# A change to a kernel

A Trainium2 kernel in Tile for eight cores. Each change is traced through the code before it is run; then its result is given, and at the end why.

## The reference

~~~python
import numpy as np
import jax
import jax.numpy as jnp
def _softmax(x, axis=-1):
    return jax.nn.softmax(x, axis=axis)
def _gelu(x):
    return jax.nn.gelu(x, approximate=True)
def _silu(x):
    return jax.nn.silu(x)
def _sigmoid(x):
    return jax.nn.sigmoid(x)
def _layernorm(x, axis=-1, eps=1e-05):
    m = jnp.mean(x, axis=axis, keepdims=True)
    v = jnp.var(x, axis=axis, keepdims=True)
    return (x - m) / jnp.sqrt(v + eps)
def _scatter_add(tgt, idx, src, axis=0):
    return tgt.at[idx].add(src)
def _segment_sum(src, seg, n):
    return jax.ops.segment_sum(src, seg, n)
kernel_name = 'mk_rec_standalone_d1_rec_r8_7edb0b'
def setup_float32(seed: int=0):
    np.random.seed(seed)
    _w = jnp.asarray
    def _rec_inputs():
        import jax
        import jax.numpy as jnp
        _rk = jax.random.key(0)
        r_x = -0.000520686 + 1.00062 * jax.random.normal(jax.random.fold_in(_rk, 1), (512, 2, 1024), jnp.float32)
        return r_x
    r_x = _rec_inputs()
    def _L0_rec_setup():
        import jax, jax.numpy as jnp
        import numpy as np
        B, L, D, F = (1024, 2, 1024, 4096)
        key = jax.random.key(0)
        k1, k2, k3 = jax.random.split(key, 3)
        scale = 1.0 / np.sqrt(D)
        x = jax.random.normal(k1, (B, L, D), dtype=jnp.float32)
        W_enc = jax.random.normal(k2, (L, D, F), dtype=jnp.float32) * scale
        b_enc = jnp.zeros((F,), dtype=jnp.float32)
        W_dec = jax.random.normal(k3, (L, F, D), dtype=jnp.float32) * scale
        b_dec = jnp.zeros((L, D), dtype=jnp.float32)
        return {'x': x, 'W_enc': W_enc, 'b_enc': b_enc, 'W_dec': W_dec, 'b_dec': b_dec}
    _L0_rec_all = _L0_rec_setup()
    _L0_rec_in = {k: v for k, v in _L0_rec_all.items() if k in ('W_enc', 'b_enc', 'W_dec', 'b_dec')}
    del _L0_rec_all
    return {'r_x': r_x, 'L0_rec_W_enc': _L0_rec_in['W_enc'], 'L0_rec_b_enc': _L0_rec_in['b_enc'], 'L0_rec_W_dec': _L0_rec_in['W_dec'], 'L0_rec_b_dec': _L0_rec_in['b_dec']}
def reference_float32(r_x, L0_rec_W_enc, L0_rec_b_enc, L0_rec_W_dec, L0_rec_b_dec):
    import jax
    import jax.numpy as jnp
    def _L0_rec_ref(x, W_enc, b_enc, W_dec, b_dec):
        import jax, jax.numpy as jnp
        import numpy as np
        B, L, D, F = (1024, 2, 1024, 4096)
        f = jax.nn.relu(jnp.einsum('bld,ldf->bf', x, W_enc) + b_enc)
        x_hat = jnp.einsum('bf,lfd->bld', f, W_dec) + b_dec
        return x_hat
    y = _L0_rec_ref(r_x, L0_rec_W_enc, L0_rec_b_enc, L0_rec_W_dec, L0_rec_b_dec)
    return y
_drawn_inputs = setup_float32
def setup_float32(seed=0):
    import zlib
    import numpy as np
    out = dict(_drawn_inputs(seed))
    spreads = {'L0_rec_b_enc': (0.0, 0.1), 'L0_rec_b_dec': (0.0, 0.1)}
    factors = {}
    for name, (base, spread) in spreads.items():
        noise = np.random.default_rng([zlib.crc32(name.encode()), seed]).standard_normal(out[name].shape)
        drawn = base * np.exp(spread * noise) if base else spread * noise
        out[name] = jnp.asarray(drawn.astype(out[name].dtype))
    for name, factor in factors.items():
        out[name] = (out[name] * factor).astype(out[name].dtype)
    return out
def setup_inputs():
    return {k: jnp.asarray(v).astype(jnp.bfloat16) for k, v in setup_float32(0).items()}
def reference(**inputs):
    out = reference_float32(**{k: v.astype(jnp.float32) for k, v in inputs.items()})
    return jax.tree.map(lambda v: v.astype(jnp.bfloat16), out)
~~~

## The kernel

This version passes the check below.

~~~python
from concourse import mybir
from concourse.libnrt import PhysicalAddress, logical_to_physical_core_id, get_dma_mask_from_physical
BF = mybir.dt.bfloat16
F32 = mybir.dt.float32
RELU = mybir.ActivationFunctionType.Relu
def input_shard_spec():
    c8 = ("core_a", "core_b", "hbm")
    return {
        "L0_rec_W_enc": (None, None, c8),
        "L0_rec_b_enc": (c8,),
        "L0_rec_W_dec": (None, None, c8),
        "L0_rec_b_dec": (None, c8),
    }
def first8(mask):
    bits = [i for i in range(16) if mask >> i & 1]
    assert len(bits) >= 8
    return sum(1 << i for i in bits[:8])
def kernel(tc, ins, outs):
    nc = tc.nc
    x = ins["r_x"].rearrange("b l d -> b (l d)")
    we = ins["L0_rec_W_enc"].rearrange("l d f -> (l d) f")
    be = ins["L0_rec_b_enc"]
    wd = ins["L0_rec_W_dec"].rearrange("l (r p c j) d -> c p (l r) (j d)", r=8, p=128, j=2)
    bd = ins["L0_rec_b_dec"]
    out = outs[0].rearrange("(t p) l d -> p t l d", p=128)
    with tc.sbuf_pool(name="sb", bufs=1) as sb, tc.psum_pool(name="ps", bufs=1) as ps:
        dummy = sb.tile([128, 512], BF, name="dummy")
        bes = sb.tile([128, 4], BF, name="bes")
        bef = sb.tile([128, 4], F32, name="bef")
        bds = sb.tile([128, 2, 128], BF, name="bds")
        fT = [[sb.tile([128, 256], BF, name=f"fT{h}_{j}") for j in range(4)] for h in range(2)]
        fA = [[sb.tile([128, 8, 256], BF, name=f"fA{h}_{j}") for j in range(4)] for h in range(2)]
        ORDER = [(0, 0), (1, 0), (0, 1), (1, 1), (2, 0), (3, 0), (2, 1), (3, 1)]
        o01 = sb.tile([128, 2, 8, 128], BF, name="o01")
        oA = [[o01[:, t] if t < 2 and l == 0 else sb.tile([128, 4 if t >= 2 and (t, l) != (3, 0) else 8, 128], BF, name=f"oA{t}_{l}")[:]
               for l in range(2)] for t in range(4)]
        part = [sb.tile([128, 2, 128], F32, name=f"part{t}") for t in range(4)]
        oL = {i: sb.tile([128, 4, 128], BF, name=f"oL{i}") for i in (4, 6, 7)}
        wds = [sb.tile([128, 2, 8, 2, 128], BF, name=f"wds{c}") for c in range(2)]
        pe = [[ps.tile([128, 256], F32, name=f"pe{h}_{j}") for j in range(4)] for h in range(2)]
        xT, W = {}, {}
        with tc.manual_schedule():
            nc.vector.memset(dummy[:], 0.0)
            def load_x(k0, nk, h0, nh):
                t = sb.tile([128, nk, 256 * nh], BF, name=f"xT{k0}_{h0}")
                nc.sync.dma_start_transpose(out=t[:], in_=x[256 * h0:256 * (h0 + nh), 128 * k0:128 * (k0 + nk)])
                for i in range(nk):
                    for h in range(nh):
                        xT[k0 + i, h0 + h] = t[:, i, 256 * h:256 * h + 256]
            def load_w(eng, k0, nk):
                t = sb.tile([128, nk, 512], BF, name=f"W{k0}")
                eng.dma_start(out=t[:], in_=we[k0 * 128:(k0 + nk) * 128, :].rearrange("(i p) f -> p i f", i=nk))
                for i in range(nk):
                    W[k0 + i] = t[:, i, :]
            def load_wd(eng, c, l, r0=0, nr=8):
                eng.dma_start(out=wds[c][:, l, r0:r0 + nr].rearrange("p r j d -> p r (j d)"),
                              in_=wd[c, :, l * 8 + r0:l * 8 + r0 + nr, :])
            S, A = nc.sync, nc.scalar
            load_x(0, 1, 0, 2)
            load_w(A, 0, 1)
            load_w(A, 1, 2)
            load_w(A, 3, 2)
            load_x(1, 2, 0, 2)
            load_x(3, 2, 0, 2)
            for k0, nk in ((5, 2), (7, 1)):
                load_x(k0, nk, 0, 2)
                load_w(S, k0, nk)
            xd = [sb.tile([128, 8, 256], BF, name=f"xd{h}") for h in range(2)]
            def load_xd(h):
                for i in range(4):
                    c0 = 1024 + 256 * i
                    S.dma_start(out=xd[h][32 * i:32 * i + 32, :, :],
                                in_=x[256 * h:256 * h + 256, c0:c0 + 256].rearrange("(b c) k -> c b k", c=32))
            load_xd(0)
            for i in range(0, 8, 2):
                t = sb.tile([128, 2, 512], BF, name=f"W{8 + i}")
                S.dma_start(out=t[:], in_=we[1024:2048, :].rearrange("(p j) f -> p j f", j=8)[:, i:i + 2, :])
                W[8 + i], W[9 + i] = t[:, 0, :], t[:, 1, :]
            load_xd(1)
            A.dma_start(out=bes[:], in_=be.rearrange("(p j) -> p j", j=4))
            S.dma_start(out=bds[:], in_=bd[:, :].partition_broadcast(128))
            load_wd(S, 0, 0)
            load_wd(S, 0, 1, 0, 4)
            load_wd(S, 0, 1, 4, 4)
            nc.vector.tensor_copy(bef[:], bes[:])
            for h in range(2):
                for j in range(8):
                    if (h, j) == (1, 0):
                        for q in range(2):
                            t = sb.tile([128, 128], BF, name=f"xT8_1{q}")
                            nc.vector.transpose(t[:], xd[1][:, 4 * q:4 * q + 4, 0:256:8])
                            xT[8, 1, q] = t[:]
                        continue
                    t = sb.tile([128, 256], BF, name=f"xT{8 + j}_{h}")
                    nc.vector.transpose(t[:], xd[h][:, :, j:256:8])
                    xT[8 + j, h] = t[:]
            for i in range(10):
                nc.tensor.matmul(pe[1][3][:], dummy[:, 0:128], dummy[:, 0:256], start=True, stop=True)
            def enc(k, h, js=range(4)):
                for j in js:
                    nc.tensor.matmul(pe[h][j][:], W[k][:, j:512:4], xT[k, h], start=(k == 0), stop=(k == 15))
            for k in range(8):
                enc(k, 0)
                enc(k, 1)
            for k in range(8, 13):
                enc(k, 0)
            for j in range(4):
                for k in range(13, 16):
                    enc(k, 0, [j])
            for q in range(2):
                for j in range(4):
                    nc.tensor.matmul(pe[1][j][:, 128 * q:128 * q + 128], W[8][:, j:512:4], xT[8, 1, q], start=False, stop=False)
            for k in range(9, 13):
                enc(k, 1)
            for j in range(4):
                for k in range(13, 16):
                    enc(k, 1, [j])
            acc0 = [pe[0][t][:].rearrange("p (l d) -> p l d", l=2) for t in range(4)]
            acc1 = [pe[1][0], pe[1][1], pe[1][2], pe[1][3], pe[0][0], pe[0][1], pe[0][2], pe[0][3], pe[1][0]]
            with tc.collective(replica_groups=[list(range(8))],
                               shared_outs=[f[:] for fh in fA for f in fh] + [o01[:]] + [oA[t][l] for t, l in ORDER[2:]] + [o[:] for o in oL.values()],
                               sems=18) as cc:
                def relu(h, j):
                    nc.scalar.activation(fT[h][j][:], pe[h][j][:], RELU, bias=bef[:, j:j + 1])
                done = cc.sems[17]
                far = {4: cc.sems[14], 6: cc.sems[15], 7: cc.sems[16]}
                early = far[7]
                bsem = {(0, 0): 0, (0, 1): 1, (0, 2): 2, (0, 3): 2, (1, 0): 3, (1, 1): 4, (1, 2): 5, (1, 3): 6}
                def bcast(h, j):
                    sem = cc.sems[bsem[h, j]]
                    inc = cc.remote_dma_broadcast_einops(fA[h][j][:], fT[h][j][:], remote_sem=sem, local_sem=done,
                                                         repeat="R p f -> S p R f")
                    if (h, j) == (0, 3):
                        cc.wait_inc(sem, 2 * inc, acquire=[fA[0][2][:], fA[0][3][:]])
                    elif (h, j) != (0, 2):
                        cc.wait_inc(sem, inc, acquire=[fA[h][j][:]])
                    if (h, j) != (1, 3):
                        sent(h, j)
                def sent(h, j, **kw):
                    cc.wait_inc(done, nc.gpsimd.remote_dma_broadcast_local_sem_inc, acquire_for_writing=[fT[h][j][:]], **kw)
                for j in range(4):
                    relu(0, j)
                relu(1, 0)
                load_wd(A, 1, 0)
                relu(1, 1)
                load_wd(A, 1, 1, 0, 4)
                load_wd(A, 1, 1, 4, 4)
                relu(1, 2)
                relu(1, 3)
                for h, j in ((0, 0), (0, 1), (1, 0), (1, 1), (0, 2), (0, 3), (1, 2)):
                    bcast(h, j)
                def dec0(t, j):
                    for r in range(8):
                        c = (t % 2) * 128
                        nc.tensor.matmul(acc0[t], fA[t // 2][j][:, r, c:c + 128], wds[0][:, :, r, j, :],
                                         start=(j == 0 and r == 0), stop=(j == 1 and r == 7))
                def fin0(t):
                    nc.vector.tensor_tensor(part[t][:], acc0[t], bds[:], mybir.AluOpType.add)
                def dec1(b, t, j, l, d0=0, d1=128):
                    for r in range(8):
                        c = (t % 2) * 128
                        nc.tensor.matmul(acc1[b][:, 0:d1 - d0], fA[t // 2][j][:, r, c:c + 128], wds[1][:, l, r, j - 2, d0:d1],
                                         start=(j == 2 and r == 0), stop=(j == 3 and r == 7))
                def fin1(b, t, l, d0=0, d1=128):
                    nc.vector.tensor_tensor(oA[t][l][:, 0, d0:d1], acc1[b][:, 0:d1 - d0], part[t][:, l, d0:d1], mybir.AluOpType.add)
                P, SP, ACT = mybir.EngineType.Pool, mybir.EngineType.SP, mybir.EngineType.Activation
                def store(eng, t, l, o, c0):
                    w = 128 * o.shape[1]
                    eng.dma_start(out=out[:, t, l, c0:c0 + w], in_=o.rearrange("p r d -> p (r d)"))
                def gather(pieces):
                    for arm in tc.SwitchCoreId([P, SP, ACT]):
                        lg = arm.logical
                        me, base = lg % 8, lg - lg % 8
                        phys = [logical_to_physical_core_id(base + r, arm.node_id_4) for r in range(8)]
                        pa0 = PhysicalAddress.from_phys(phys[0])
                        masks = [first8(get_dma_mask_from_physical(phys[r], phys[0])) for r in range(8)]
                        if 7 in pieces:
                            sent(1, 3, block_collective=me == 0)
                        for i in pieces:
                            t, l = ORDER[i]
                            o, split, sem = oA[t][l], i in far, cc.sems[6 + max(i, 1)]
                            ls = early if i in (0, 1, 7) else done
                            if me:
                                if split and me >= 4:
                                    o, sem = oL[i][:], far[i]
                                for d0, d1 in ((0, 64), (64, 128)) if i == 7 else ((0, 128),):
                                    cc.remote_dma(o[:, me % (4 if split else 8), d0:d1], oA[t][l][:, 0, d0:d1], remote_sem=sem, local_sem=ls,
                                                  pid=pa0.pnc, routing_id=pa0.rid, dma_engine_mask=masks[me])
                                if i < 6:
                                    cc.wait_inc(ls, 8, acquire_for_writing=[oA[t][l]])
                                elif i == 7:
                                    cc.wait_inc(done, 8, acquire_for_writing=[oA[2][1]], block_collective=True)
                                    cc.wait_inc(early, 16, acquire_for_writing=[oA[3][1]], block_collective=True)
                                continue
                            if i == 0:
                                continue
                            if i == 1:
                                cc.wait_inc(sem, 112, acquire=[o01[:]])
                                nc.sync.dma_start(out=out[:, 0:2, 0, :], in_=o01[:].rearrange("p t r d -> p t (r d)"))
                                continue
                            cc.wait_inc(sem, 8 * (7 if not split else 6 if i == 7 else 3), acquire=[o])
                            store(nc.scalar if i in (2, 6) else nc.sync, t, l, o, 0)
                            if split:
                                cc.wait_inc(far[i], 64 if i == 7 else 32, acquire=[oL[i][:]])
                                store(nc.sync, t, l, oL[i][:], 512)
                for h in range(2):
                    for j in range(2):
                        for t in (2 * h, 2 * h + 1):
                            dec0(t, j)
                    fin0(2 * h)
                    fin0(2 * h + 1)
                for i, (t, l) in enumerate(ORDER):
                    if i == 7:
                        for b, d in ((7, 0), (8, 64)):
                            dec1(b, t, 2, l, d, d + 64)
                            dec1(b, t, 3, l, d, d + 64)
                            fin1(b, t, l, d, d + 64)
                        break
                    if i == 4:
                        dec1(4, 2, 2, 0)
                        dec1(5, 3, 2, 0)
                    elif i != 5:
                        dec1(i, t, 2, l)
                    dec1(i, t, 3, l)
                    fin1(i, t, l)
                    if i == 1:
                        gather((0, 1))
                        bcast(1, 3)
                gather(range(2, 8))
~~~

## The check

Each version is built for the chip and then run in the instruction-level simulator with its race detector on. The run must end, and the outputs must be finite and agree with the reference within bounds. A version can fail by a data race, a semaphore race, a deadlock, NaN or inf, wrong values, a read of memory that it has not written, or a refusal by the build. The simulator fills memory that was never written with NaN and refuses most reads of bytes that still belong to an earlier tile. Tile gives a tile its slot at its first write; tiles of one tag take their slots in the order in which the code first writes them, while other ready work may be reordered; a deadlock over slots is found when the kernel is built.

## Change 1, to the kernel above

~~~diff
--- before.py
+++ after.py
@@ -119,11 +119,11 @@
             acc1 = [pe[1][0], pe[1][1], pe[1][2], pe[1][3], pe[0][0], pe[0][1], pe[0][2], pe[0][3], pe[1][0]]
             with tc.collective(replica_groups=[list(range(8))],
                                shared_outs=[f[:] for fh in fA for f in fh] + [o01[:]] + [oA[t][l] for t, l in ORDER[2:]] + [o[:] for o in oL.values()],
-                               sems=18) as cc:
+                               sems=13) as cc:
                 def relu(h, j):
                     nc.scalar.activation(fT[h][j][:], pe[h][j][:], RELU, bias=bef[:, j:j + 1])
-                done = cc.sems[17]
-                far = {4: cc.sems[14], 6: cc.sems[15], 7: cc.sems[16]}
+                done = cc.sems[12]
+                far = {4: cc.sems[4], 6: cc.sems[10], 7: cc.sems[11]}
                 early = far[7]
                 bsem = {(0, 0): 0, (0, 1): 1, (0, 2): 2, (0, 3): 2, (1, 0): 3, (1, 1): 4, (1, 2): 5, (1, 3): 6}
                 def bcast(h, j):
@@ -178,7 +178,7 @@
                             sent(1, 3, block_collective=me == 0)
                         for i in pieces:
                             t, l = ORDER[i]
-                            o, split, sem = oA[t][l], i in far, cc.sems[6 + max(i, 1)]
+                            o, split, sem = oA[t][l], i in far, cc.sems[(7, 7, 8, 9, 0, 1, 2, 3)[i]]
                             ls = early if i in (0, 1, 7) else done
                             if me:
                                 if split and me >= 4:
~~~

### Trace

1. The diff, in order.
 - `sems=18` becomes `sems=13`.
 - `done` moves from index 17 to 12.
 - `far` moves from 14, 15, 16 to 4, 10, 11; `early` follows `far[7]` to 11.
 - The gather semaphore changes from `6 + max(i, 1)` (7, 7, 8, 9, 10, 11, 12, 13) to the tuple 7, 7, 8, 9, 0, 1, 2, 3.
 - No buffer, bank, tag, shape or engine changes.

2. Are all indices in range? Broadcasts use 0 to 6, gather uses 7, 8, 9 and 0 to 3, `far` uses 4, 10, 11, and `done` uses 12. The highest is 12 of 13, so none is out of range.

3. Sharing introduced, on core 0 as receiver:
 - sem 0: broadcast (0,0) and piece 4 from cores 1 to 3.
 - sem 1: broadcast (0,1) and piece 5 from seven cores.
 - sem 2: broadcasts (0,2) and (0,3), and piece 6.
 - sem 3: broadcast (1,0) and piece 7.
 - sem 4: broadcast (1,1) and piece 4 from cores 4 to 7.
 - Sems 5, 6, 7, 8, 9 and 10 keep one remote purpose each.

4. Does `early` at 11 collide with anything? On cores 1 to 7 it takes local increments of pieces 0, 1 and 7: 8 + 8, then two halves, matched by waits of 8, 8 and 16. On core 0 it receives piece 7 from cores 4 to 7: 4 × 2 × 8 = 64, the printed wait. It had both roles as index 16, and no new role lands on 11.

5. Do the counts still agree? Piece 4 on sem 0 brings 3 × 8 = 24, matching `8 * 3`; on sem 4 four senders bring 32. Piece 5 brings 56, matching `8 * 7`. Piece 6 brings 24 on sem 2 and 32 on sem 10. Piece 7 brings 3 × 2 × 8 = 48 on sem 3, matching `8 * 6`. `wait_inc` takes increments rather than totals: successive waits of 8 on `done` already rely on this. Totals close, provided each broadcast wait is over before the later use begins.

6. Question: can piece 4's increment reach core 0's sem 0 before its wait for (0,0)? A sender needs `dec1(4,2,3,0)`, hence `fA[1][3]` from all eight cores, including core 0's `bcast(1, 3)`. That broadcast stands after the seven others and `gather((0, 1))`. The order holds if core 0's earlier receive waits finish before that broadcast is issued.

7. Where do those waits hold? `cc.wait_inc(sem, inc, acquire=[fA[h][j][:]])` names the buffer whose readers must be held; these are the matmuls of `dec0` and `dec1`. The explicit `block_collective=True` on the final `done` and `early` waits, and `block_collective=me == 0` in the last `sent`, indicate that a plain wait does not stop later collective commands. The body of `wait_inc` is not printed, so this is the reading its arguments support, not a certainty.

8. On that reading, follow core 0. Its broadcast (1,3) needs `fT[1][3]`, written by `relu(1, 3)` after encode, and its place behind earlier broadcasts. In `gather((0, 1))` core 0 skips piece 0; for piece 1 it waits 112 for `o01` and stores from SP. Nothing there holds core 0's `bcast(1, 3)` until its TensorE has passed sem 0, and no decode result of core 0 enters a message. The Trainium skill's architecture page says engines run in parallel and synchronise only through semaphores, so no implicit order fills the gap.

9. Could the data chain guarantee sem 0 is at least full by then? Core r's piece 4 proves that the broadcasts arrived at core r. It does not prove that core s's (0,0) landed at core 0. The DMA page of the skill says DMAs are not ordered by issue and warns that increments of two transfers sharing a semaphore can fill one wait. Piece 4's 8 could therefore stand in for a missing part of (0,0), releasing the read of `fA[0][0]` early. Even with the usual timing, the wait and foreign increment have no ordering edge.

10. The other reuses. Sem 1 with piece 5, sem 2 with piece 6, sem 3 with piece 7 and sem 4 with piece 4 have the same form. Under a Pool-blocking `wait_inc`, waits 0, 1, 3, 4 and 2 all stand before `bcast(1, 3)`, and every reuse would be closed by it. That is the main route to a pass.

11. Deadlock: wait amounts match increments and issue order is unchanged, so none follows. PSUM and SBUF access is untouched.

12. Weighing: the riskiest change is piece 4 on sems 0 and 4. Only blocking receive waits on core 0's issuing queue would order it, and the `block_collective` arguments point against that. The forecast is a semaphore race, with a pass quite possible.

Verdict before the run: it fails with a semaphore race (chance of passing: 42 in 100).

### Result

The version failed with a semaphore race.

~~~text
concourse.bass_interp.WorkerRaceCondition: Worker process crashed during simulation: 1 (exit code 1)
Worker 1 raised bass_rust.SemaphoreRace: core 7 (I-2565) increments semaphore 105:collective_4_88 from 16 to 24 and is ordered neither after PE (I-22230)'s wait for it >= 16 nor after core 1 (I-390) (incremented it to 2), core 5 (I-390) (incremented it to 4), core 3 (I-390) (incremented it to 6), core 4 (I-390) (incremented it to 8), core 2 (I-390) (incremented it to 10), core 6 (I-390) (incremented it to 12), core 7 (I-390) (incremented it to 14), core 0 (I-390) (incremented it to 16), which that wait counted: on hardware it may land first and be what that wait saw instead.
~~~

## Trying a fix

Steps 6 to 10 found this fault. The `SemaphoreRace` shows core 7's `I-2565` adding 8, 16 to 24, unordered after PE `I-22230` or eight `I-390` broadcasts: likely sem 4 with piece 4, else sem 1 with piece 5. Pool must wait sems 0 to 4 before `bcast(1, 3)`.

~~~diff
--- before.py
+++ after.py
@@ -132,7 +132,7 @@
                                                          repeat="R p f -> S p R f")
                     if (h, j) == (0, 3):
-                        cc.wait_inc(sem, 2 * inc, acquire=[fA[0][2][:], fA[0][3][:]])
+                        cc.wait_inc(sem, 2 * inc, acquire=[fA[0][2][:], fA[0][3][:]], block_collective=True)
                     elif (h, j) != (0, 2):
-                        cc.wait_inc(sem, inc, acquire=[fA[h][j][:]])
+                        cc.wait_inc(sem, inc, acquire=[fA[h][j][:]], block_collective=bsem[h, j] < 5)
                     if (h, j) != (1, 3):
                         sent(h, j)
~~~

Core 0 now issues `bcast(1, 3)` only after Pool has seen 16 on sems 0, 1, 3 and 4 and 32 on sem 2. Pieces 4 to 7 need `fA[1][3]`, so their increments follow the counted ones. All cores send in one order before each wait, so no cycle appears, and the totals stay. The remaining risks are the counts padded at the join on cores 1 to 7 and an unseen rule for a blocking wait with `acquire`. Chance of passing: 84 in 100.

The patched version passed the check.

The run confirms that blocking Pool waits on slots 0 to 4 cure the fault for the check; it does not show whether slot 4 or slot 1 was reported, and the patched version was not run on a chip. "Pool must wait" is too strong: ordering `bcast(1, 3)` after PE's waits would also do. The patch adds more order than needed: on every core each of these waits also holds the next broadcast. The waits could follow the seven-broadcast loop instead (not run).

## Why change 1 failed

The deciding rule comes from the tools: a plain `cc.wait_inc` executes nothing; it holds this core's later reads and writes of the `acquire` buffers, and here it does not hold `bcast(1, 3)`. A later increment needs an order after that wait or after the increments it counted. Of PE's work, core 0's `fT[1][3]` needs only the encode matmuls, which PE runs before the decode waits. Before the change, slots 10 to 16 had no broadcast waits.

On a chip. By the printed message and the DMA page, core 7's 8 may land first and fill that wait, so PE could read the broadcast buffer early (not run).

The trace in hindsight. Step 8 decided it, resting on step 7, which inferred from `block_collective=True` that a plain wait holds no queue. The body of `wait_inc` was not printed, so this was a well-supported guess; the settled rule confirms it. Step 10's route to a pass is closed for plain waits, and the patched version opens it by making those waits block Pool. Steps 3 and 5 recount correctly: 24, 32, 56, 24, 32 and 48. The other reuses named in step 10 have the same form, and the patched version orders them too. Step 12 is too narrow where it says that only blocking receive waits on core 0's issuing queue would order the reuse: an order of `bcast(1, 3)` after PE's waits would do so as well.

To carry over. When a collective semaphore slot is reused for a later purpose, check that the later increments are ordered after the consuming engine's earlier wait, or after the increments which that wait counted, for instance through a blocking wait for them; a plain `cc.wait_inc` executes nothing: it holds this core's later reads and writes of its `acquire` buffers, and does not itself hold the Pool queue.
